# A change to a kernel

A Trainium2 kernel in raw Bass. Each change is traced through the code before it is run; then its result is given, and at the end why.

## The inputs

From the reference program:

~~~python
kernel_name = 'mk_prb_d2_jaxref_r8_e65a12'
~~~

The reference program's inputs, by name, type and shape:

~~~text
L0_attn_hidden_states: float32 [4, 256, 256]
L0_attn_q_a_w: float32 [192, 256]
L0_attn_q_a_ln_w: float32 [192]
L0_attn_q_a_ln_b: float32 [192]
L0_attn_q_b_w: float32 [2048, 192]
L0_attn_q_rope_w: float32 [1024, 192]
L0_attn_kv_a_w: float32 [128, 256]
L0_attn_kv_a_ln_w: float32 [64]
L0_attn_kv_a_ln_b: float32 [64]
L0_attn_kv_b_w: float32 [4096, 64]
L0_attn_o_w: float32 [256, 2048]
L0_ffn_w_norm: float32 [256]
L0_ffn_w_router: float32 [256, 32]
L0_ffn_w_gate: float32 [32, 256, 176]
L0_ffn_w_up: float32 [32, 256, 176]
L0_ffn_w_down: float32 [32, 176, 256]
L0_ffn_sw_gate: float32 [256, 704]
L0_ffn_sw_up: float32 [256, 704]
L0_ffn_sw_down: float32 [704, 256]
L0_ffn_w_shared_gate: float32 [256, 1]
L1_attn_Wq: float32 [256, 256]
L1_attn_Wk: float32 [256, 256]
L1_attn_Wv: float32 [256, 256]
L1_attn_Wo: float32 [256, 256]
L1_attn_o_norm_w: float32 [16]
L1_ffn_Wg: float32 [8, 256]
L1_ffn_W1: float32 [896, 256]
L1_ffn_W2: float32 [256, 896]
L1_ffn_W3: float32 [896, 256]
L1_ffn_A1: float32 [8, 32, 256]
L1_ffn_B1: float32 [8, 896, 32]
L1_ffn_A2: float32 [8, 32, 896]
L1_ffn_B2: float32 [8, 256, 32]
L1_ffn_A3: float32 [8, 32, 256]
L1_ffn_B3: float32 [8, 896, 32]
~~~

## The kernel

This version passes the check below. Parts that the changes do not touch are left out, as marked.

~~~python
from contextlib import ExitStack
import numpy as np
import concourse.bass as bass
from concourse import mybir
F32 = mybir.dt.float32
F32R = mybir.dt.float32r
BF16 = mybir.dt.bfloat16
U32 = mybir.dt.uint32
ALU = mybir.AluOpType
ACT = mybir.ActivationFunctionType
AX = mybir.AxisListType
P = 128
B, S, D = 4, 256, 256
TOK = B * S
NT = TOK // P
QT = S // P
KD = D // P
H0, QL, KVL, DN, DR, DV = 16, 192, 64, 128, 64, 128
PAIRS = H0 // 2
UNITS = 2 * B
LATW = QL + KVL + 2 * DR
E0, TOPK0, F0, FS, CAP = 32, 4, 176, 704, 128
FH = F0 // 2
NF = -(-FS // P)
SETS = 2
EPP = 5
LOOPED = PAIRS - 2
TURNS = {(0, 0): 0, (1, 2): 1, (3, 1): 2, (4, 2): 3, (6, 1): 4}
GATES = {(0, 2): 0, (2, 1): 1, (4, 0): 2, (5, 2): 3, (7, 1): 4}
HIDDEN = {(0, 2): 0, (2, 1): 1, (4, 1): 2, (5, 2): 3, (7, 1): 4}
FIRST_ROWS, FIRST_GATE, FIRST_HIDDEN = (6, 1), (7, 1), (7, 1)
assert EPP * LOOPED == E0 - 2
H1, CHUNK, TOPK1 = 16, 32, 4
D1 = D // H1
NB = S // CHUNK
GROUPS = 8
HG = H1 // 2
F1, E1, R1 = 896, 8, 32
ER = E1 * R1
NF1 = F1 // P
CH = 512
BIG = 1e30
HUGE = 3e38
def columns(spec):
    at, out = 0, {}
    for name, n in spec:
        out[name] = (at, n)
        at += n
    return out, at
CF, CF_N = columns([("ident", P), ("q_even", S), ("q_odd", S), ("q_sin", S), ("k_cos", QT * DR), ("k_sin", QT * DR),
# ... lines 51 to 53 left out
CB, CB_N = columns([("ident", P), ("before", P), ("ones", P), ("causal", P)])
BC, BC_N = columns([("lat_w", QL + KVL), ("lat_b", QL + KVL), ("w_norm", D), ("o_norm", D1)])
SMALL = 2304
REGIONS = (SMALL, 4 * NT * D, 18432, 6672, 6400)
ROUNDED = 3 * 2 * TOK
SB_COLS = CF_N + BC_N + NT * D + sum(REGIONS)
def tables():
    cf = np.zeros((P, CF_N), np.float32)
    cb = np.zeros((P, CB_N), np.float32)
    def put(name, a):
        at, n = CF[name]
        cf[:, at:at + n] = np.asarray(a, np.float32).reshape(P, n)
    def putb(name, a):
        at, n = CB[name]
        cb[:, at:at + n] = a
# ... lines 69 to 82 left out
    put("iota", np.tile(np.arange(E0), (P, 1)))
# ... lines 84 to 87 left out
    put("sin1", np.concatenate([-s1, s1], -1).reshape(QT, P, D1).transpose(1, 0, 2))
    own = np.arange(S)[:, None] // CHUNK
    n = np.arange(NB)[None, :]
    def rows(a):
        return np.repeat(a.reshape(QT, P, 1, NB), H1, 2).transpose(1, 0, 2, 3)
# ... lines 93 to 95 left out
    put("later", np.tile(NB - 1 - np.arange(NB), (P, 1)))
    mine = (i[:, None] // D1 == np.arange(HG)[None, :]).astype(np.float32)
    put("head_mean", mine / CHUNK)
    put("head_scale", -mine * D1 ** -0.5)
    put("eps_norm", np.full((P, 1), 1e-5))
    putb("ident", np.eye(P))
    putb("before", i[:, None] < i[None, :])
    putb("ones", 1.0)
    putb("causal", np.where(i[None, :] > i[:, None], BIG, 0.0))
    return cf, cb.astype(mybir.dt.np(BF16))
def lay_out(a):
    f = {k: np.asarray(v) for k, v in a.items()}
    def tiles(w):
        return w.reshape(-1, P, w.shape[1]).transpose(1, 0, 2)
    def rep(*v):
        return np.tile(np.concatenate(v)[None, :], (P, 1))
    def swap(w):
        return np.concatenate([w[..., DR // 2:, :], w[..., :DR // 2, :]], -2)
# ... lines 114 to 148 left out
    def __init__(self, whole, at, n):
        self.whole, self.at, self.end = whole, at, at + n
    def take(self, *shape):
        n = int(np.prod(shape))
        assert self.at + n <= self.end, "the strip is full"
        ap = self.whole[:, self.at:self.at + n]
        self.at += n
        if len(shape) == 2:
            return ap.rearrange("p (a b) -> p a b", b=shape[1])
        if len(shape) == 3:
            return ap.rearrange("p (a b c) -> p a b c", b=shape[1], c=shape[2])
        return ap
    def take_b(self, *shape):
        n = int(np.prod(shape))
        ap = self.take(n // 2).bitcast(BF16)
        if len(shape) == 2:
            return ap.rearrange("p (a b) -> p a b", b=shape[1])
        if len(shape) == 3:
            return ap.rearrange("p (a b c) -> p a b c", b=shape[1], c=shape[2])
        return ap
def along(ap, *dims):
    for at, n in dims:
        ap = ap.unsqueeze(at)
        shape = list(ap.shape)
        shape[at] = n
        ap = ap.broadcast_to(shape)
    return ap
def at_least(eng, sem, n):
    if not isinstance(n, int) or n > 0:
        eng.wait_ge(sem, n)
def program(nc, t, y):
    ctx = ExitStack()
    with ctx:
        def sem(name):
            return ctx.enter_context(nc.semaphore(name))
        sb = ctx.enter_context(nc.sbuf_tensor("sb", [P, SB_COLS], F32))
        rd = ctx.enter_context(nc.sbuf_tensor("rounded", [P, ROUNDED], F32))
        cb = ctx.enter_context(nc.sbuf_tensor("cb", [P, CB_N], BF16))
        bank = [ctx.enter_context(nc.psum_tensor(f"bank{i}", [P, 512], F32)) for i in range(8)]
# ... lines 188 to 196 left out
        def strip(region):
            return Strip(region, 0, region.shape[1])
        def table(name, *shape):
            at, n = CF[name]
            ap = cf[:, at:at + n]
            if len(shape) == 2:
                return ap.rearrange("p (a b) -> p a b", b=shape[1])
            return ap
        def row(name):
            at, n = BC[name]
            return rows[:, at:at + n]
        def tableb(name):
            at, n = CB[name]
            return cb[:, at:at + n]
# ... lines 211 to 331 left out
        buf = nc.dram_tensor("expert_in", [E0 * CAP, D], F32).ap()
        res = nc.dram_tensor("expert_out", [E0 * CAP, D], F32).ap()
# ... lines 334 to 362 left out
            sem(n) for n in ("at_s", "at_min", "at_exp", "at_inv", "at_norm", "at_t", "at_tout", "at_pv", "at_ctx"))
        op_mm, op_add = sem("op_mm"), sem("op_add")
        l1_sd = sem("l1_sd")
        w3_in, b13_in, w2_in = sem("w3_in"), sem("b13_in"), sem("w2_in")
        qkv_mm, rope_mul, rope_add, v_out, qkT_mm, qkT_out = (
            sem(n) for n in ("qkv_mm", "rope_mul", "rope_add", "v_out", "qkT_mm", "qkT_out"))
        kmean_set, kmean_done, blk_mm, blk_step = (sem(n) for n in ("kmean_set", "kmean_done", "blk_mm", "blk_step"))
        blk_beats, blk_count, rest_beats, rest_count = (
            sem(n) for n in ("blk_beats", "blk_count", "rest_beats", "rest_count"))
        r1_step, r1_sub, r1_exp, r1_own, r1_share = (sem(n) for n in ("r1_step", "r1_sub", "r1_exp", "r1_own", "r1_share"))
        fill_mm, fill_out, step_mask, low_rank = (sem(n) for n in ("fill_mm", "fill_out", "step_mask", "low_rank"))
        bl_q, bl_bias, bl_s, bl_min, bl_exp, bl_inv, bl_t, bl_tout, bl_v, bl_o = (
            sem(n) for n in ("bl_q", "bl_bias", "bl_s", "bl_min", "bl_exp", "bl_inv", "bl_t", "bl_tout", "bl_v", "bl_o"))
        on_sq, on_step, on_sd, on_done = (sem(n) for n in ("on_sq", "on_step", "on_sd", "on_done"))
        f_mm, f_silu, f_h, f_x, f_x2, f_a2, f_am2, f_down = (
            sem(n) for n in ("f_mm", "f_silu", "f_h", "f_x", "f_x2", "f_a2", "f_am2", "f_down"))
        y_done, stored = sem("y_done"), sem("stored")
        def r(ap):
            return ap.bitcast(F32R)
        def merged(w):
            return w.rearrange("p (h c) -> p h c", h=2)[:, :, 0:DR]
        def rope(w):
            return w.rearrange("p (h c) -> p h c", h=2)[:, :, DR:3 * DR]
        def fills():
            out = [("low", j, h, c) for j in range(2) for h in range(2) for c in range(TOK // CH)]
            out += [("mask", k, h, c) for k in range(2) for h in range(2) for c in range(TOK // CH)]
            return out + [("share", k, 0, c) for k in range(2) for c in range(TOK // CH)]
        def turn_bank(g):
            return g % 4 if g < 8 else (2 if g < 12 else 6) + g % 2
        def uses():
            out = [(0, 0)]
            for f in range(1, NF1):
                out += [(f, 0), (f - 1, 1)]
            return out + [(NF1 - 1, 1)]
        first_heads, rest_heads = slice(0, QT * H1), slice(QT * H1, NT * H1)
        def compare(eng, heads, beats, step, d):
            eng.tensor_tensor(beats[d - 1], score_blk[:, heads, 0:NB - d], score_blk[:, heads, d:NB], ALU.is_ge)\
                .then_inc(step, 1)
        def count(eng, heads, beats, compared, step):
            ranks = rank.rearrange("p t (h n) -> p (t h) n", n=NB)[:, heads, :]
            for d in range(1, NB):
                eng.wait_ge(compared, d)
                eng.tensor_tensor(ranks[:, :, d:NB], ranks[:, :, d:NB], beats[d - 1], ALU.add).then_inc(step, 1)
                eng.wait_ge(step, 2 * d - 1)
                eng.tensor_tensor(ranks[:, :, 0:NB - d], ranks[:, :, 0:NB - d], beats[d - 1], ALU.subtract)\
                    .then_inc(step, 1)
                eng.wait_ge(step, 2 * d)
        block = ctx.enter_context(nc.Block())
        @block.sync
        def _(sp):
            x_t = t["x"].rearrange("(t p) d -> p t d", p=P)
            for i in range(4):
                sp.dma_start(acc[:, 2 * i:2 * i + 2, :], x_t[:, 2 * i:2 * i + 2, :]).then_inc(x_in[i], 16)
            sp.dma_start(cf, t["consts"]).then_inc(cf_in, 16)
            sp.dma_start(rows, t["rows"]).then_inc(rows_in, 16)
# ... lines 418 to 422 left out
            def expert_gate_up(e, s):
                sp.dma_start(w_gu[s], t["w_gate_up"][bass.ds(e, 1)].rearrange("o p k n -> p (o k) n"))\
                    .then_inc(ew_in[s], 16)
            def expert_down(e, s):
                sp.dma_start(w_dn[s][0:FH], t["w_down"][bass.ds(e, 1)].rearrange("o p k n -> p (o k) n"))\
                    .then_inc(ed_in[s], 16)
            def expert_rows(e, s):
                sp.dma_start(xe[:, s, :], buf[bass.ds(e * CAP, CAP), :]).then_inc(eb_in[s], 16)
# ... lines 431 to 435 left out
            def pair_weights(p, i):
                rows_r = t["w_rope"][bass.ds(p, 1)].rearrange("o l g c -> l (o g c)")
                sp.dma_start(w_pair[i], t["w_pair"][bass.ds(p, 1)].rearrange("o p n -> p (o n)")).then_inc(pair_in[i], 16)
                sp.dma_start(rope_raw[i][:, 0, :], rows_r[0:P]).then_inc(pair_in[i], 16)
                for a in (0, QL - P):
                    sp.dma_start(rope_raw[i][a:a + QL - P, 1, :], rows_r[P:QL]).then_inc(pair_in[i], 16)
# ... lines 442 to 447 left out
            def next_experts(base, odd):
                for j in range(EPP):
                    e, s = base + j, (odd + j) % SETS
                    sp.wait_ge(ex_g, e + 1)
                    expert_rows(e + SETS, s)
                    expert_gate_up(e + SETS, s)
                    sp.wait_ge(ex_done, e + 1)
                    expert_down(e + SETS, s)
# ... lines 456 to 472 left out
            sp.dma_start(b13, t["b13"]).then_inc(b13_in, 16)
            sp.wait_ge(bl_q, GROUPS * HG)
            sp.wait_ge(bl_s, GROUPS * HG)
            for dst, name in ((w2, "w2"), (a2, "a2"), (b2, "b2")):
                sp.dma_start(dst, t[name]).then_inc(w2_in, 16)
# ... lines 478 to 482 left out
        def _(pool):
# ... lines 484 to 487 left out
            for u in range(2 * NF):
                pool.wait_ge(sh_act, 2 * u + 2)
                pool.tensor_tensor(hT[:, u // 2, (u % 2) * CH:(u % 2 + 1) * CH], sgate[:, u % 2, :], sup[:, u % 2, :],
                                   ALU.mult).then_inc(sh_h, 1)
            def split_rope(i, before):
                pool.wait_ge(pair_in[i], 64 * before + 64)
                nothing = zeros.rearrange("p (g c) -> p g c", g=2)
                for k, hi, lo in ((0, w_hi[i], w_lo[i]), (1, w_rhi[i], w_rlo[i])):
                    raw = rope_raw[i][:, k, :].rearrange("p (g c) -> p g c", g=2)
                    pool.tensor_tensor(r(rope(hi)), raw, nothing, ALU.add).then_inc(rope_split, 1)
                for n, (k, hi, lo) in enumerate(((0, w_hi[i], w_lo[i]), (1, w_rhi[i], w_rlo[i]))):
                    raw = rope_raw[i][:, k, :].rearrange("p (g c) -> p g c", g=2)
                    pool.wait_ge(rope_split, 4 * (2 * before + i) + 1 + n)
                    pool.tensor_tensor(r(rope(lo)), raw, rope(hi), ALU.subtract).then_inc(rope_split, 1)
            for p in range(2):
# ... lines 503 to 509 left out
            pool.sem_inc(ye_free, SETS)
            def store(e, s, before):
                pool.wait_ge(ex_y, e + 1)
                pool.dma_start(res[bass.ds(e * CAP, CAP), :], ye[:, s, :]).then_inc(y_stored[s], 16)
                pool.wait_ge(y_stored[s], 16 * before + 16)
                pool.sem_inc(ye_free, 1)
            with pool.Fori(0, LOOPED // 2) as i:
# ... lines 517 to 546 left out
        def _(act):
# ... lines 548 to 551 left out
            def turned_copy(g, dst):
                act.wait_ge(turned, g + 1)
                act.activation(dst[:, :, (g % 4) * 2 * P:(g % 4 + 1) * 2 * P],
                               bank[turn_bank(g)][:, :].rearrange("p (k n) -> p k n", k=KD), ACT.Copy)\
                    .then_inc(turned_out, 1)
# ... lines 557 to 574 left out
            def expert_tanh(e, s):
                act.wait_ge(ex_g, e + 1)
                act.activation(e_act[0:FH, s], bank[1][0:FH, 0:2 * P].rearrange("p (f n) -> p f n", f=2), ACT.Tanh,
                               scale=0.5).then_inc(ex_act, 1)
            def experts_in(u, base, odd, count=EPP):
                for place in range(3):
                    j = GATES.get((u, place), count)
                    if j < count:
                        expert_tanh(base + j + 1, (odd + j + 1) % 2)
            def unit(p, u):
                g = UNITS * p + u
                copy_probsT(act, g - 3, (u - 3) % 4)
                act.wait_ge(at_min, g + 1)
                at_least(act, at_t, g - 3)
                for q in range(QT):
                    act.activation(probs[:, u % 4, q, :], bank[3 + u % 2][:, q * S:(q + 1) * S], ACT.Exp, scale=-1.0,
                                   bias=row_min[:, u % 4, q:q + 1], accum_out=row_sum[:, u % 4, q:q + 1])\
                        .then_inc(at_exp, 1)
            def copy_probsT(act, g, slot):
                if isinstance(g, int) and g < 0:
                    return
                act.wait_ge(at_t, g + 1)
                at_least(act, at_pv, g - 1)
                act.activation(probsT[:, slot % 2], bank[5 + slot % 2][:, :].rearrange("p (a b) -> p a b", a=QT), ACT.Copy)\
                    .then_inc(at_tout, 1)
# ... lines 600 to 611 left out
                copy_probsT(act, g, g % 4)
            act.wait_ge(cf_in, 16)
            for i in range(NT):
                act.wait_ge(ln_mv, NT + i + 1)
                act.activation(sd[:, i:i + 1], mv[:, i, 1:2], ACT.Sqrt, bias=table("eps_norm")).then_inc(l1_sd, 1)
                if i in (3, 5, 7):
                    turned_copy(8 + (i - 3) // 2, x1T)
            for i in range(NT):
                if i == 4:
                    turned_copy(11, x1T)
                act.wait_ge(qkv_mm, i + 1)
                src = bank[5 + 2 * (i % 2)]
                act.activation(v_tok[:, i, :], src[:, 0:D], ACT.Copy)
                act.activation(logit1[:, i, :], src[:, D:D + E1], ACT.Copy).then_inc(v_out, 1)
            for i in range(NT):
                act.wait_ge(qkT_mm, i + 1)
                act.activation(qkT[:, :, i * P:(i + 1) * P], bank[i % 4][:, :].rearrange("p (a n) -> p a n", a=4), ACT.Copy)\
                    .then_inc(qkT_out, 1)
            act.wait_ge(r1_sub, 1)
            act.activation(expo1, logit1, ACT.Exp).then_inc(r1_exp, 1)
            for n, (what, j, h, c) in enumerate(fills()):
                act.wait_ge(fill_mm, n + 1)
                cols = slice(c * CH, (c + 1) * CH)
                dst = {"low": am_step[j][:, h, cols], "mask": r((first_maskT, second_maskT)[j][:, h, cols]),
                       "share": shareT[:, j, cols]}[what]
                act.activation(dst, bank[4 + n % 4][:, :], ACT.Copy).then_inc(fill_out, 1)
            def unit1(g, u):
                copy_probs1T(g - 2, (u - 2) % HG)
                act.wait_ge(bl_min, 2 * g + 2)
                at_least(act, bl_t, g - 3)
                at_least(act, bl_inv, g - 3)
                for q, (a, b) in enumerate(((0, P), (P, 3 * P))):
                    act.activation(probs1[:, u % 4, a:b], masked[:, u % 4, a:b], ACT.Exp, scale=-1.0,
                                   bias=row_min[:, u % 4, q:q + 1], accum_out=row_sum[:, u % 4, q:q + 1])\
                        .then_inc(bl_exp, 1)
            def copy_probs1T(g, u):
                if isinstance(g, int) and g < 0:
                    return
                act.wait_ge(bl_t, g + 1)
                at_least(act, bl_v, g - 1)
                act.activation(probs1T[:, u % 2, :], bank[5 + u % 2][:, 0:3 * P], ACT.Copy).then_inc(bl_tout, 1)
            for u in range(HG):
                unit1(u, u)
            with act.Fori(0, GROUPS // 2 - 1) as i:
                for k in range(2):
                    for u in range(HG):
                        unit1(HG * (2 * i + 1 + k) + u, u)
            for u in range(HG):
                unit1(HG * (GROUPS - 1) + u, u)
            for g in range(GROUPS * HG - 2, GROUPS * HG):
                copy_probs1T(g, g % HG)
            act.wait_ge(bl_o, GROUPS * HG)
            act.activation(squares, o_tok.rearrange("p t (h d) -> p (t h) d", d=D1), ACT.Square).then_inc(on_sq, 1)
            act.wait_ge(on_step, 2)
            act.activation(o_sd, o_var, ACT.Sqrt).then_inc(on_sd, 1)
            m = 0
            for c in range(TOK // CH):
                for n, (f, k) in enumerate(uses()):
                    act.wait_ge(f_mm, m + 1)
                    at_least(act, f_x, m - 1)
                    act.activation(f_act[:, m % 2, :], bank[2 * (f % 3)][:, :], ACT.Silu).then_inc(f_silu, 1)
                    m += 1
                    if c == 0 and n == 4:
                        for g in range(12, 16):
                            turned_copy(g, oT)
        @block.vector
        def _(dve):
            for i in range(NT):
                dve.wait_ge(x_in[i // 2], 16)
                dve.bn_stats(stats[:, i, :], acc[:, i, :]).then_inc(ln_stats, 1)
            for i in range(NT):
                dve.wait_ge(ln_stats, i + 1)
                dve.bn_aggr(mv[:, i, :], stats[:, i, :]).then_inc(ln_mv, 1)
            dve.wait_ge(ln_mv, NT)
            dve.tensor_scalar(var, mv[:, :, 1], 1e-5, None, ALU.add).then_inc(ln_var, 1)
            dve.wait_ge(ln_sd, 1)
            dve.reciprocal(rstd, sd).then_inc(ln_rstd, 1)
# ... lines 689 to 813 left out
            def rows_out(s):
                dve.tensor_copy(xeT[s], bank[1][:, 0:KD * P].rearrange("p (k n) -> p k n", k=KD)).then_inc(ex_tout, 1)
            def results_out(e, s, rows):
                dve.wait_ge(ex_done, e + 1)
                dve.wait_ge(ye_free, e + 1)
                dve.tensor_copy(ye[:, s, :], bank[1][:, KD * P:KD * P + D]).then_inc(ex_y, 1)
                if rows:
                    rows_out(1 - s)
            def hidden(e, s):
                dve.wait_ge(ex_act, e + 1)
                gate_up = bank[1][0:FH, :].rearrange("p (j f n) -> p j f n", j=2, f=2)
                dve.scalar_tensor_tensor(e_gu[0:FH, s], e_act[0:FH, s], 1.0, gate_up[:, 0], ALU.add, ALU.mult)\
                    .then_inc(ex_gu, 1)
                dve.wait_ge(ex_gu, e + 1)
                dve.scalar_tensor_tensor(e_hid[0:FH, s], e_gu[0:FH, s], 0.5, gate_up[:, 1], ALU.mult, ALU.mult)\
                    .then_inc(ex_h, 1)
            def experts_in(u, place, base, odd, count=EPP):
                j = TURNS.get((u, place), EPP)
                if j <= count and j < EPP:
                    results_out(base + j, (odd + j) % 2, j < count)
                j = HIDDEN.get((u, place), count)
                if j < count:
                    hidden(base + j + 1, (odd + j + 1) % 2)
            def effective_qk(p, i):
                dve.wait_ge(at_m, 2 * p + 1)
                at_least(dve, at_q, 6 * (p - 1))
                m = bank[0][:, :].rearrange("p (h k n) -> p h k n", h=2, k=2)[:, :, :, 0:KVL]
                for k, hi in ((0, w_hi[i]), (1, w_rhi[i])):
                    dve.tensor_copy(r(merged(hi)), m[:, :, k]).then_inc(at_split, 1)
                for k, hi, lo in ((0, w_hi[i], w_lo[i]), (1, w_rhi[i], w_rlo[i])):
                    dve.wait_ge(at_split, 2 * p + 1 + k)
                    ins = dve.tensor_tensor(r(merged(lo)), m[:, :, k], merged(hi), ALU.subtract)
                ins.then_inc(at_eff, 1)
            def effective_vo(p, where):
                dve.wait_ge(at_m, 2 * p + 2)
                for h in range(2):
                    rows_h = slice(h * KVL, (h + 1) * KVL)
                    ins = dve.tensor_copy(w_vo[rows_h, bass.ds(p, 1), :], where[rows_h, h * D:(h + 1) * D].unsqueeze(1))
                ins.then_inc(at_eff, 1)
# ... lines 853 to 868 left out
            def minimum(g, u):
                dve.wait_ge(at_s, g + 1)
                at_least(dve, at_exp, 2 * g - 6)
                dve.tensor_reduce(row_min[:, u % 4, :], bank[3 + u % 2][:, :].rearrange("p (q n) -> p q n", q=QT),
                                  AX.X, ALU.min).then_inc(at_min, 1)
            def normalise(g, u):
                dve.wait_ge(at_exp, 2 * g + 2)
                dve.reciprocal(row_inv[:, u % 4, :], row_sum[:, u % 4, :]).then_inc(at_inv, 1)
                dve.wait_ge(at_inv, g + 1)
                for q in range(QT):
                    ins = dve.tensor_scalar(probs[:, u % 4, q, :], probs[:, u % 4, q, :], row_inv[:, u % 4, q:q + 1], None,
                                            ALU.mult)
                ins.then_inc(at_norm, 1)
            def context(g, p, u):
                dve.wait_ge(at_pv, g + 1)
                b, h = u // 2, u % 2
                dve.tensor_copy(ctxT[h * KVL:(h + 1) * KVL, bass.ds(p, 1), b * S:(b + 1) * S],
                                bank[2 + 5 * h][0:KVL, 0:S].unsqueeze(1)).then_inc(at_ctx, 1)
# ... lines 887 to 904 left out
            def first_expert(u, place):
                if (u, place) == FIRST_ROWS:
                    dve.wait_ge(ex_t, 1)
                    rows_out(0)
                if (u, place) == FIRST_HIDDEN:
                    hidden(0, 0)
# ... lines 911 to 920 left out
            G = PAIRS * UNITS
# ... lines 922 to 925 left out
            def normal1(i):
                dve.wait_ge(l1_sd, i + 1)
                dve.reciprocal(rstd[:, i:i + 1], sd[:, i:i + 1]).then_inc(ln_rstd, 1)
                dve.wait_ge(ln_rstd, i + 2)
                dve.tensor_scalar(xn1[:, i, :], acc[:, i, :], mv[:, i, 0:1], rstd[:, i:i + 1], ALU.subtract, ALU.mult)\
                    .then_inc(xn_done, 1)
# ... lines 932 to 967 left out
            dve.wait_ge(qkT_out, NT)
            dve.tensor_reduce(kblock, qkT[:, 2:4, :].rearrange("p k (n c) -> p k n c", c=CHUNK), AX.X, ALU.add)\
                .then_inc(kmean_done, 1)
            dve.wait_ge(kmean_done, 1)
# ... lines 972 to 1014 left out
                compare(dve, first_heads, beats_first, blk_beats, d)
            count(dve, first_heads, beats_first, blk_beats, blk_count)
            def own_queries(G, b, k, u):
                at_least(dve, bl_s, HG * (G - 1))
                dve.tensor_scalar(q_head[k][:, u, :], qkT[:, k, bass.ds(b * S, S)], table("head_scale")[:, u:u + 1], None,
                                  ALU.mult).then_inc(bl_q, 1)
            def own_bias(G, b, k):
                at_least(dve, bl_min, 2 * HG * (G - 1))
                if not (isinstance(b, int) and b == 0):
                    dve.wait_ge(rest_count, 2 * (NB - 1))
                half = slice(k * HG * NB, (k + 1) * HG * NB)
                dve.tensor_scalar(bias_g[:, k], rank[:, bass.ds(QT * b, QT), half], TOPK1 - 0.5, BIG, ALU.is_gt, ALU.mult)\
                    .then_inc(bl_bias, 1)
                dve.wait_ge(bl_bias, 2 * G + 1)
                by_head = bias_g[:, k].rearrange("p q (u n) -> p q u n", n=NB)
                dve.tensor_tensor(by_head, by_head,
                                  along(table("future", QT, NB), (2, HG)), ALU.max)\
                    .then_inc(bl_bias, 1)
            def masked_minimum(g, G, k, u, meanwhile):
                dve.wait_ge(bl_s, g + 1)
                dve.wait_ge(bl_bias, 2 * G + 2)
                at_least(dve, bl_exp, 2 * g - 6)
                meanwhile()
                for q, (a, b) in enumerate(((0, P), (P, 3 * P))):
                    n = (b - a) // CHUNK
                    dve.tensor_tensor_reduce(
                        masked[:, u % 4, a:b].rearrange("p (n c) -> p n c", c=CHUNK),
                        bank[3 + u % 2][:, a:b].rearrange("p (n c) -> p n c", c=CHUNK),
                        along(bias_g[:, k, q, u * NB:u * NB + n], (2, CHUNK)), 1.0, HUGE, ALU.add, ALU.min,
                        row_min[:, u % 4, q:q + 1]).then_inc(bl_min, 1)
            def inverse(g, u):
                dve.wait_ge(bl_exp, 2 * g + 2)
                at_least(dve, bl_o, g - 3)
                dve.reciprocal(row_inv[:, u % 4, :], row_sum[:, u % 4, :]).then_inc(bl_inv, 1)
            def head_out(g, b, k, u):
                dve.wait_ge(bl_v, g + 1)
                dve.wait_ge(bl_inv, g + 1)
                h = (k * HG + u) * D1
                dve.tensor_tensor(o_tok[:, bass.ds(QT * b, QT), h:h + D1],
                                  bank[2 + 5 * (u % 2)][:, 0:2 * P].rearrange("p (q n) -> p q n", q=QT)[:, :, u * D1:(u + 1) * D1],
                                  along(row_inv[:, u % 4, :], (2, D1)), ALU.mult).then_inc(bl_o, 1)
            def group(G, b, k, before, after):
                if after is not None:
                    own_bias(G + 1, after, 1 - k)
                for u in range(HG):
                    g = HG * G + u
                    masked_minimum(g, G, k, u, lambda: own_queries(G + 1, after, 1 - k, u) if after is not None else None)
                    if u >= 4:
                        head_out(g - 4, b, k, u - 4)
                    elif before is not None:
                        head_out(g - 4, before, 1 - k, u + 4)
                    if u >= 2 or before is not None:
                        inverse(g - 2, (u - 2) % HG)
                    if before is None and u < NB - 1:
                        compare(dve, rest_heads, beats_rest, rest_beats, u + 1)
            own_bias(0, 0, 0)
            for u in range(HG):
                own_queries(0, 0, 0, u)
            group(0, 0, 0, None, 0)
            with dve.Fori(0, GROUPS // 2 - 1) as i:
                group(2 * i + 1, i, 1, i, i + 1)
                group(2 * i + 2, i + 1, 0, i, i + 1)
            group(GROUPS - 1, B - 1, 1, B - 1, None)
            G = GROUPS * HG
            inverse(G - 2, HG - 2)
            inverse(G - 1, HG - 1)
            for g in range(G - 4, G):
                head_out(g, B - 1, 1, g % HG)
            o_heads = o_tok.rearrange("p t (h d) -> p (t h) d", d=D1)
            o_var_f, o_inv_f = o_var.rearrange("p t h -> p (t h)"), o_inv.rearrange("p t h -> p (t h)")
            dve.wait_ge(on_sq, 1)
            dve.tensor_reduce(o_var_f, squares, AX.X, ALU.add).then_inc(on_step, 1)
            dve.wait_ge(on_step, 1)
            dve.tensor_scalar(o_var, o_var, 1.0 / D1, 1e-6, ALU.mult, ALU.add).then_inc(on_step, 1)
            dve.wait_ge(on_sd, 1)
            dve.reciprocal(o_inv, o_sd).then_inc(on_step, 1)
            dve.wait_ge(on_step, 3)
            dve.tensor_tensor(o_heads, o_heads, along(o_inv_f, (2, D1)), ALU.mult).then_inc(on_step, 1)
            dve.wait_ge(on_step, 4)
            dve.tensor_tensor(o_heads, o_heads, along(row("o_norm"), (1, NT * H1)), ALU.mult).then_inc(on_done, 2)
            m = 0
            for c in range(TOK // CH):
                cols = slice(c * CH, (c + 1) * CH)
                for f, k in uses():
                    dve.wait_ge(f_silu, m + 1)
                    dve.tensor_tensor(f_act[:, m % 2, :], f_act[:, m % 2, :], bank[2 * (f % 3) + 1][:, :], ALU.mult)\
                        .then_inc(f_h, 1)
                    dve.wait_ge(f_h, m + 1)
                    if k == 0:
                        at_least(dve, f_a2, c)
                        dve.tensor_tensor(h_first[:, f, :], f_act[:, m % 2, :], shareT[:, 0, cols], ALU.mult)\
                            .then_inc(f_x, 1)
                    else:
                        at_least(dve, f_down, 4 * c)
                        dve.tensor_tensor(h_both[:, f, :], f_act[:, m % 2, :], shareT[:, 1, cols], ALU.mult)\
# ... lines 1110 to 1126 left out
        def _(pe):
            def turn(g, src, ready):
                pe.wait_ge(ready, 2 * (g % 4) + 2)
                at_least(pe, turned_out, g - 3)
                for k in range(KD):
                    for i in range(2):
                        mm = pe.transpose(bank[g % 4][:, (2 * k + i) * P:(2 * k + i + 1) * P],
                                          src[:, 2 * (g % 4) + i, k * P:(k + 1) * P], ident)
                mm.then_inc(turned, 1)
# ... lines 1136 to 1155 left out
            def shared_up(u):
                f, c = u // 2, u % 2
                at_least(pe, sh_act, 2 * u - 2)
                for j in range(2):
                    for k in range(KD):
                        mm = pe.matmul(bank[2 * (u % 2) + j][:, :],
                                       sw_up[:, k, (j * NF + f) * P:(j * NF + f + 1) * P],
                                       x2T[:, k, c * CH:(c + 1) * CH], start=(k == 0), stop=(k == KD - 1))
                mm.then_inc(sh_mm, 1)
            def latents_turn(i):
                at_least(pe, latT_out, 5 * (i - 1))
                dst = bank[4 + i % 2][:, :].rearrange("p (a n) -> p a n", a=4)
                pe.transpose(dst[:, 0, :], lat[:, i, 0:P], ident)
                pe.transpose(dst[:, 1, :], kv_tok[:, i, 0:2 * KVL], ident)
                pe.transpose(dst[:, 2, :], kv_tok[:, i, KVL:3 * KVL], ident)
                pe.transpose(dst[:, 3, :], lat[:, i, P:QL + QL - P], ident).then_inc(latT_mm, 1)
            pe.wait_ge(up_in, 16)
            for u in range(2 * NF):
# ... lines 1174 to 1177 left out
                if u == 7:
                    pe.wait_ge(rt_mask, 1)
                    pe.wait_ge(cb_in, 16)
                    pe.matmul(bank[6][:, 0:NT * E0], tableb("before"), maskb.rearrange("p t e -> p (t e)"),
                              start=True, stop=False, skip_group_check=True)
                    for i in range(NT - 1):
# ... lines 1184 to 1190 left out
            for i in range(NT):
# ... lines 1192 to 1195 left out
                mm.then_inc(sh_down, 1)
            def rows_turn(s, before):
                pe.wait_ge(eb_in[s], 16 * before + 16)
                for k in range(KD):
                    mm = pe.transpose(bank[1][:, k * P:(k + 1) * P], xe[:, s, k * P:(k + 1) * P], ident)
                return mm
            def gate_up(e, s, before):
                pe.wait_ge(ex_tout, e + 1)
                pe.wait_ge(ew_in[s], 16 * before + 16)
                for j in range(4):
                    for k in range(KD):
                        mm = pe.matmul(bank[1][0:FH, j * P:(j + 1) * P], w_gu[s][:, k, j * FH:(j + 1) * FH],
                                       xeT[s][:, k, :], start=(k == 0), stop=(k == KD - 1))
                mm.then_inc(ex_g, 1)
            def down(e, s, before):
                pe.wait_ge(ed_in[s], 16 * before + 16)
                for f in range(2):
                    mm = pe.matmul(bank[1][:, KD * P:KD * P + D], e_hid[0:FH, s, f, :], w_dn[s][0:FH, f, :],
                                   start=(f == 0), stop=(f == 1))
                mm.then_inc(ex_done, 1)
            def experts_in(u, place, base, before, odd, count=EPP):
                j = TURNS.get((u, place), EPP)
                if j <= count and j < EPP:
                    pe.wait_ge(ex_h, base + j + 1)
                    if j < count:
                        rows_turn((odd + j + 1) % 2, before + (odd + j + 1) // 2)
                    down(base + j, (odd + j) % 2, before + (odd + j) // 2)
                j = GATES.get((u, place), count)
                if j < count:
                    gate_up(base + j + 1, (odd + j + 1) % 2, before + (odd + j + 1) // 2)
            def first_expert(u, place):
                if (u, place) == FIRST_ROWS:
                    rows_turn(0, 0).then_inc(ex_t, 1)
                if (u, place) == FIRST_GATE:
                    gate_up(0, 0, 0)
            def merge_qk(p, i, turn_):
                pe.wait_ge(pair_in[i], 64 * turn_ + 64)
                at_least(pe, at_qrope, 6 * p)
                for h in range(2):
                    for k in range(2):
                        mm = pe.matmul(bank[0][:, (2 * h + k) * P:(2 * h + k + 1) * P], w_q[i][:, h, k * P:(k + 1) * P],
                                       w_vk[i][:, h, KVL:3 * KVL], start=True, stop=True)
                mm.then_inc(at_m, 1)
            def merge_vo(p, i, where):
                for h in range(2):
                    mm = pe.matmul(where[:, h * D:(h + 1) * D], w_vk[i][:, h, h * KVL:h * KVL + 2 * KVL], w_o[i][:, h, :],
                                   start=True, stop=True)
                mm.then_inc(at_m, 1)
            def project(p, m, i, where):
                c, part = m // 3, (2, 0, 1)[m % 3]
                if m == 0:
                    pe.wait_ge(rope_split, 4 * p + 4)
                half, cols = slice(c * CH, (c + 1) * CH), slice(part * P, (part + 1) * P)
                terms = ((w_hi, q_hi), (w_hi, q_lo), (w_lo, q_hi), (w_rhi, q_rest), (w_rlo, q_rest))
                for n, (w, q) in enumerate(terms):
                    mm = pe.matmul(where[:, :], r(w[i][:, cols]), r(q[:, half]), start=(n == 0), stop=(n == len(terms) - 1))
                mm.then_inc(at_q, 1)
            def scores(g, p, u, i):
                b, h = u // 2, u % 2
                pe.wait_ge(at_qe, 4 * p + 2 * (b // 2) + 2)
                at_least(pe, at_exp, 2 * g - 2)
                for q in range(QT):
                    mm = pe.matmul(bank[3 + u % 2][:, q * S:(q + 1) * S],
                                   qb[i][:, h, b * S + q * P:b * S + (q + 1) * P], keys[:, h, b * S:(b + 1) * S],
                                   start=True, stop=True)
                mm.then_inc(at_s, 1)
            def probs_turn(g, u):
                pe.wait_ge(at_norm, g + 1)
                at_least(pe, at_tout, g - 1)
                dst = bank[5 + u % 2][:, :].rearrange("p (k n) -> p k n", k=QT)
                for k in range(QT):
                    for q in range(QT):
                        mm = pe.transpose(dst[:, k, q * P:(q + 1) * P], probs[:, u % 4, q, k * P:(k + 1) * P], ident)
                mm.then_inc(at_t, 1)
            def values(g, u):
                b, h = u // 2, u % 2
                pe.wait_ge(at_tout, g + 1)
                at_least(pe, at_ctx, g - 1)
                for k in range(QT):
                    mm = pe.matmul(bank[2 + 5 * h][0:KVL, 0:S], kv_tok[:, QT * b + k, 0:KVL],
                                   probsT[:, u % 2, k, :], start=(k == 0), stop=(k == QT - 1))
                mm.then_inc(at_pv, 1)
# ... lines 1278 to 1314 left out
            G = PAIRS * UNITS
# ... lines 1316 to 1320 left out
            def turn1(g, src, ready, n):
                pe.wait_ge(ready, n)
                at_least(pe, turned_out, g - 1)
                for k in range(KD):
                    for i in range(2):
                        mm = pe.transpose(bank[turn_bank(g)][:, (2 * k + i) * P:(2 * k + i + 1) * P],
                                          src[:, 2 * (g % 4) + i, k * P:(k + 1) * P], ident)
                mm.then_inc(turned, 1)
# ... lines 1329 to 1358 left out
            pe.wait_ge(v_out, NT)
            for n, (what, j, h, c) in enumerate(fills()):
                if n == 4:
                    pe.wait_ge(kmean_done, 1 + KD * HG)
                    for i in range(NT):
                        for k in range(KD):
                            mm = pe.matmul(bank[i // 4][:, (i % 4) * P:(i % 4 + 1) * P], qkT[:, k, i * P:(i + 1) * P],
                                           kmean[:, k, i // QT, :], start=(k == 0), stop=(k == KD - 1))
                        mm.then_inc(blk_mm, 1)
                at_least(pe, fill_out, n - 3)
                dst = bank[4 + n % 4]
                if what == "low":
                    for k in range(KD):
                        mm = pe.matmul(dst[:, :], a13[:, k, j * ER + h * P:j * ER + (h + 1) * P],
                                       x1T[:, k, c * CH:(c + 1) * CH], start=(k == 0), stop=(k == KD - 1))
                elif what == "mask":
                    pe.wait_ge(r1_own, NT * j + 4 * c + 4)
                    for i in range(4):
                        mm = pe.matmul(dst[:, i * P:(i + 1) * P], expert_of[j][:, 4 * c + i, h * P:(h + 1) * P], identb,
                                       start=True, stop=True)
                else:
                    pe.wait_ge(r1_share, 4 * (n - 16) + 4)
                    for i in range(4):
                        mm = pe.transpose(dst[:, i * P:(i + 1) * P], share_rep[:, 4 * (n - 16) + i, :], ident)
                mm.then_inc(fill_mm, 1)
            def scores1(g, b, k, u):
                pe.wait_ge(bl_q, g + 1)
                at_least(pe, bl_min, 2 * g - 2)
                dst = bank[3 + u % 2]
                keys = qkT[:, 2 + k, bass.ds(b * S, S)]
                pe.matmul(dst[:, 0:P], q_head[k][:, u, 0:P], qkT[:, 2 + k, bass.ds(b * S, P)], start=True, stop=False,
                          skip_group_check=True)
                pe.matmul(dst[:, 0:P], identb, tableb("causal"), start=False, stop=True, skip_group_check=True)
                pe.matmul(dst[:, P:3 * P], q_head[k][:, u, P:S], keys, start=True, stop=False, skip_group_check=True)
                pe.matmul(dst[:, 2 * P:3 * P], identb, tableb("causal"), start=False, stop=True, skip_group_check=True)\
                    .then_inc(bl_s, 1)
            def probs1_turn(g, u):
                pe.wait_ge(bl_exp, 2 * g + 2)
                at_least(pe, bl_tout, g - 1)
                for j in range(3):
                    mm = pe.transpose(bank[5 + u % 2][:, j * P:(j + 1) * P], probs1[:, u % 4, j * P:(j + 1) * P], ident)
                mm.then_inc(bl_t, 1)
            def values1(g, b, k, u):
                pe.wait_ge(bl_tout, g + 1)
                at_least(pe, bl_o, g - 1)
                dst = bank[2 + 5 * (u % 2)]
                v = [v_tok[:, bass.ds(QT * b + j, 1), k * P:(k + 1) * P].rearrange("p o n -> p (o n)") for j in range(QT)]
                pe.matmul(dst[:, 0:P], probs1T[:, u % 2, 0:P], v[0], start=True, stop=True)
                pe.matmul(dst[:, P:2 * P], probs1T[:, u % 2, P:2 * P], v[0], start=True, stop=False)
                pe.matmul(dst[:, P:2 * P], probs1T[:, u % 2, 2 * P:3 * P], v[1], start=False, stop=True).then_inc(bl_v, 1)
            def group(G, b, k, before):
                for u in range(HG):
                    g = HG * G + u
                    scores1(g, b, k, u)
                    if u >= 2:
                        probs1_turn(g - 2, u - 2)
                    elif before is not None:
                        probs1_turn(g - 2, u + HG - 2)
                    if u >= 3:
                        values1(g - 3, b, k, u - 3)
                    elif before is not None:
                        values1(g - 3, before, 1 - k, u + HG - 3)
            pe.wait_ge(fill_out, len(fills()))
            group(0, 0, 0, None)
            with pe.Fori(0, GROUPS // 2 - 1) as i:
                group(2 * i + 1, i, 1, i)
                group(2 * i + 2, i + 1, 0, i)
            group(GROUPS - 1, B - 1, 1, B - 1)
            G = GROUPS * HG
            probs1_turn(G - 2, HG - 2)
            values1(G - 3, B - 1, 1, HG - 3)
            probs1_turn(G - 1, HG - 1)
            values1(G - 2, B - 1, 1, HG - 2)
            values1(G - 1, B - 1, 1, HG - 1)
            def hidden1(f, c, m):
                at_least(pe, f_h, m)
                for j in range(2):
                    dst, a = bank[2 * (f % 3) + j], j * F1 + f * P
                    for k in range(KD):
                        pe.matmul(dst[:, :], w13[:, k, a:a + P], x1T[:, k, c * CH:(c + 1) * CH], start=(k == 0), stop=False,
                                  skip_group_check=True)
                    for h in range(2):
                        mm = pe.matmul(dst[:, :], b13[:, h, a:a + P], am_first[j][:, h, c * CH:(c + 1) * CH],
                                       start=False, stop=(h == 1), skip_group_check=True)
                mm.then_inc(f_mm, 1)
            def hidden2(f, c, m):
                pe.wait_ge(f_h, m)
                for j in range(2):
                    dst, a = bank[2 * (f % 3) + j], j * F1 + f * P
                    for h in range(2):
                        mm = pe.matmul(dst[:, :], b13[:, h, a:a + P], am_step[j][:, h, c * CH:(c + 1) * CH],
                                       start=False, stop=(h == 1), skip_group_check=True)
                mm.then_inc(f_mm, 1)
            pe.wait_ge(low_rank, 4)
            pe.wait_ge(b13_in, 16)
            pe.wait_ge(bl_o, GROUPS * HG)
            m = 0
            for c in range(TOK // CH):
                if c:
                    pe.wait_ge(y_done, 4 * c)
                done = {}
# ... lines 1460 to 1491 left out
def kernel(**inputs):
    import concourse.bacc as bacc
    from concourse.bass_utils import run_bass_kernel_spmd
    arrays = lay_out(inputs)
    nc = bacc.Bacc("TRN2", target_bir_lowering=False, num_devices=1)
    t = {name: nc.dram_tensor(f"in_{name}", a.shape, mybir.dt.from_np(a.dtype), kind="ExternalInput").ap()
         for name, a in arrays.items()}
    y = nc.dram_tensor("out", (TOK, D), F32, kind="ExternalOutput").ap()
    program(nc, t, y)
    r = run_bass_kernel_spmd(nc, [{f"in_{name}": a for name, a in arrays.items()}], core_ids=[0])
    return r.results[0]["out"].reshape(B, S, D)
~~~

## The check

Each version is built for the chip and then run in the instruction-level simulator with its race detector on. The run must end, and the outputs must be finite and agree with the reference within bounds. A version can fail by a data race, a semaphore race, a deadlock, NaN or inf, wrong values, a read of memory that it has not written, or a refusal by the build. The simulator fills memory that was never written with NaN and refuses most reads of bytes that still belong to an earlier tile.

## Change 1, to the kernel above

~~~diff
--- before.py
+++ after.py
@@ -387,6 +387,7 @@
             out = [("low", j, h, c) for j in range(2) for h in range(2) for c in range(TOK // CH)]
             out += [("mask", k, h, c) for k in range(2) for h in range(2) for c in range(TOK // CH)]
             return out + [("share", k, 0, c) for k in range(2) for c in range(TOK // CH)]
+        score_bank = [bank[i] for i in (3, 4, 0, 1)]
         def turn_bank(g):
             return g % 4 if g < 8 else (2 if g < 12 else 6) + g % 2
         def uses():
@@ -636,7 +637,7 @@
                        "share": shareT[:, j, cols]}[what]
                 act.activation(dst, bank[4 + n % 4][:, :], ACT.Copy).then_inc(fill_out, 1)
             def unit1(g, u):
-                copy_probs1T(g - 2, (u - 2) % HG)
+                copy_probs1T(g - 3, (u - 3) % HG)
                 act.wait_ge(bl_min, 2 * g + 2)
                 at_least(act, bl_t, g - 3)
                 at_least(act, bl_inv, g - 3)
@@ -658,7 +659,7 @@
                         unit1(HG * (2 * i + 1 + k) + u, u)
             for u in range(HG):
                 unit1(HG * (GROUPS - 1) + u, u)
-            for g in range(GROUPS * HG - 2, GROUPS * HG):
+            for g in range(GROUPS * HG - 3, GROUPS * HG):
                 copy_probs1T(g, g % HG)
             act.wait_ge(bl_o, GROUPS * HG)
             act.activation(squares, o_tok.rearrange("p t (h d) -> p (t h) d", d=D1), ACT.Square).then_inc(on_sq, 1)
@@ -1039,7 +1040,7 @@
                     n = (b - a) // CHUNK
                     dve.tensor_tensor_reduce(
                         masked[:, u % 4, a:b].rearrange("p (n c) -> p n c", c=CHUNK),
-                        bank[3 + u % 2][:, a:b].rearrange("p (n c) -> p n c", c=CHUNK),
+                        score_bank[u % 4][:, a:b].rearrange("p (n c) -> p n c", c=CHUNK),
                         along(bias_g[:, k, q, u * NB:u * NB + n], (2, CHUNK)), 1.0, HUGE, ALU.add, ALU.min,
                         row_min[:, u % 4, q:q + 1]).then_inc(bl_min, 1)
             def inverse(g, u):
@@ -1059,10 +1060,10 @@
                 for u in range(HG):
                     g = HG * G + u
                     masked_minimum(g, G, k, u, lambda: own_queries(G + 1, after, 1 - k, u) if after is not None else None)
-                    if u >= 4:
-                        head_out(g - 4, b, k, u - 4)
+                    if u >= 5:
+                        head_out(g - 5, b, k, u - 5)
                     elif before is not None:
-                        head_out(g - 4, before, 1 - k, u + 4)
+                        head_out(g - 5, before, 1 - k, u + HG - 5)
                     if u >= 2 or before is not None:
                         inverse(g - 2, (u - 2) % HG)
                     if before is None and u < NB - 1:
@@ -1078,7 +1079,7 @@
             G = GROUPS * HG
             inverse(G - 2, HG - 2)
             inverse(G - 1, HG - 1)
-            for g in range(G - 4, G):
+            for g in range(G - 5, G):
                 head_out(g, B - 1, 1, g % HG)
             o_heads = o_tok.rearrange("p t (h d) -> p (t h) d", d=D1)
             o_var_f, o_inv_f = o_var.rearrange("p t h -> p (t h)"), o_inv.rearrange("p t h -> p (t h)")
@@ -1383,8 +1384,8 @@
                 mm.then_inc(fill_mm, 1)
             def scores1(g, b, k, u):
                 pe.wait_ge(bl_q, g + 1)
-                at_least(pe, bl_min, 2 * g - 2)
-                dst = bank[3 + u % 2]
+                at_least(pe, bl_min, 2 * g - 6)
+                dst = score_bank[u % 4]
                 keys = qkT[:, 2 + k, bass.ds(b * S, S)]
                 pe.matmul(dst[:, 0:P], q_head[k][:, u, 0:P], qkT[:, 2 + k, bass.ds(b * S, P)], start=True, stop=False,
                           skip_group_check=True)
@@ -1410,14 +1411,14 @@
                 for u in range(HG):
                     g = HG * G + u
                     scores1(g, b, k, u)
-                    if u >= 2:
-                        probs1_turn(g - 2, u - 2)
+                    if u >= 3:
+                        probs1_turn(g - 3, u - 3)
                     elif before is not None:
-                        probs1_turn(g - 2, u + HG - 2)
-                    if u >= 3:
-                        values1(g - 3, b, k, u - 3)
+                        probs1_turn(g - 3, u + HG - 3)
+                    if u >= 4:
+                        values1(g - 4, b, k, u - 4)
                     elif before is not None:
-                        values1(g - 3, before, 1 - k, u + HG - 3)
+                        values1(g - 4, before, 1 - k, u + HG - 4)
             pe.wait_ge(fill_out, len(fills()))
             group(0, 0, 0, None)
             with pe.Fori(0, GROUPS // 2 - 1) as i:
@@ -1425,11 +1426,10 @@
                 group(2 * i + 2, i + 1, 0, i)
             group(GROUPS - 1, B - 1, 1, B - 1)
             G = GROUPS * HG
-            probs1_turn(G - 2, HG - 2)
-            values1(G - 3, B - 1, 1, HG - 3)
-            probs1_turn(G - 1, HG - 1)
-            values1(G - 2, B - 1, 1, HG - 2)
-            values1(G - 1, B - 1, 1, HG - 1)
+            for g in range(G, G + 4):
+                if g < G + 3:
+                    probs1_turn(g - 3, (g - 3) % HG)
+                values1(g - 4, B - 1, 1, (g - 4) % HG)
             def hidden1(f, c, m):
                 at_least(pe, f_h, m)
                 for j in range(2):
~~~

### Trace

1. The diff in order.
   - It adds `score_bank` = banks 3, 4, 0, 1.
   - ACT `unit1` copies transposed probabilities three units back, and its tail becomes three copies (`bl_t`, `bl_v`, `bl_tout`, banks 5/6, `probs1T`).
   - DVE `masked_minimum` reads `score_bank[u % 4]`.
   - DVE `group` runs `head_out` five units back (`bl_o`, banks 2/7, `row_inv`), and its tail loop starts at G-5.
   - PE `scores1` waits `bl_min` at 2g-6 and writes `score_bank[u % 4]`.
   - PE `group` transposes three units back and runs values four back. Its tail is a loop over four trips.

2. Score banks. `scores1(g)` overwrites the bank used by g-4 after `at_least(pe, bl_min, 2 * g - 6)`. `bl_min` rises twice a unit, so 2(g-4)+2 = 2g-6 means both reduces of g-4 have completed. For g=4 that is 2, and for g=63 it is 120. HG=8 is a multiple of 4, so `u % 4` equals g mod 4 on both engines. The shapes are unchanged and each bank holds 512 columns, of which 384 are used.

3. Are banks 0 and 1 free when g=2 and g=3 first write them? The block-score matmuls wrote `bank[i // 4]`, i=0..7, which are banks 0 and 1, earlier on the PE queue. Their readers fall in the partly omitted DVE stretch. `scores1(2)` waits `bl_q` 3, and `own_queries(0,0,0,u)` follows `count(dve, first_heads, ...)`, whose comparisons need `score_blk`. The line that copies bank 1 is not printed, so this rests on an unseen line and nothing is claimed against it. After the attention, `hidden1` takes banks 0 and 1 only after `pe.wait_ge(bl_o, GROUPS * HG)`.

4. ACT at unit g. `copy_probs1T(g-3)` waits `bl_t` g-2 and `bl_v` g-4. The latter means values(g-5), the last reader of that `probs1T` slot, is done. `(u-3) % HG` has the parity of g-3. For g=0..2 the integer guard skips the copy. In the Fori the smallest g-3 is 8-3 = 5, which is valid. The exp then needs `bl_t` g-3 (transposes through g-4), which frees `probs1[g % 4]`, and `bl_inv` g-3, which frees `row_sum`. These hold under the new lag.

5. PE at step g. `probs1_turn(g-3)` waits `bl_exp` 2g-4 and `bl_tout` g-4, so copy(g-5) has emptied its bank 5/6. `values1(g-4)` waits `bl_tout` g-3 and `bl_o` g-5, so head_out(g-6) has left bank 2 or 7. The group-crossing arguments `u + HG - 3` and `u + HG - 4` give units 5..7 and 4..7 of the previous group, with `before` and `1 - k` belonging to it.

6. Can the steady state lock? Take g=20, which is middle group 2, u=4.
   - DVE minimum(20) needs scores(20), which needs minimum(16) and follows values(15) on PE step 19.
   - values(15) needs copy(15) at ACT unit 18, which needs transpose(15) at PE step 18, which needs exp(15).
   - DVE head_out(15) needs values(15) and inverse(15), the latter issued at step 17.
   - DVE inverse(18) needs exp(18) and `bl_o` 15; head_out(15) has just taken the count to 16.
   Every dependency points to earlier work, so no cycle appears here.

7. `row_inv` reuse. inverse(g-2) writes slot (g-2)%4, last read by head_out(g-6), and the wait in `inverse` is `at_least(dve, bl_o, g - 3)`. With argument g-2 this is g-5, reached one step earlier. At step g, head_out(g-5) reads slot (g-1)%4, a different slot that inverse(g-1) overwrites only at step g+1. Within groups the wait is therefore satisfied and the data is safe.

8. Count `bl_o` over the DVE queue. Group 0 has `before` None, so head_out runs for u=5,6,7 only: units 0, 1, 2, three increments. Groups 1 to 7 each run eight, because u<5 takes the `elif` arm: 56. After `group(GROUPS - 1, ...)`, `bl_o` can reach 59, with head_out(58) the last. At the last step, g=63, head_out(63-5) = head_out(58) agrees.

9. The DVE tail has G = 64. `inverse(G - 2, HG - 2)` is inverse(62): it waits `bl_exp` 126 and `bl_o` 59, which is met. `inverse(G - 1, HG - 1)` is inverse(63): it waits `bl_exp` 128 and `bl_o` 60. Could anything supply the sixtieth increment? `bl_o` is incremented in `head_out` alone among the printed lines, and PE's wait for `GROUPS * HG` = 64 matches 64 head_outs exactly. head_out(59), the sixtieth, is the first trip of `for g in range(G - 5, G)`, which stands after inverse(63) in the same DVE program. The wait is therefore ahead of its own only producer.

10. Does the wait hold the queue? `dve.wait_ge` is an instruction in the engine's single in-order stream, and the Trainium skill states that each engine has its own instruction stream and that the VectorE queue is strict FIFO. DVE stops there. Before the change, head_out ran four units back, so group 7 ended with head_out(59), a count of 60, and the same wait passed. The shift by one removed exactly that increment.

11. The rest of the tail. PE's loop issues transposes 61, 62, 63 and values 60 to 63 with units 5..7 and 4..7. values1(61) waits `bl_o` 60, so PE also stops, and ACT stops in copy_probs1T(63): it needs `bl_v` 62, the count that values(61) would bring. `act.wait_ge(bl_o, 64)` and the PE feed-forward wait can never be met.

12. Weighing. Steps 2 and 4 to 7 close on their waits; step 3 leaves one unseen reader of bank 1, a possibility only. Step 9 is certain on every schedule: DVE waits for `bl_o` 60 while its own later instruction is the one that would raise it from 59. The forecast is a hang at the end of the second attention, whether found at build or in the run.

Verdict before the run: it deadlocks (chance of passing: 2 in 100).

### Result

The version deadlocked.

~~~text
DeadlockException: Deadlock detected!
simulate(): machine quiescent with 18 timeline(s) still parked — deadlock:
  Core 0: DVE waits for an instruction of its own.
  The program has branches, so an instruction said to be still to come may never run.
  Core 0: DVE is stuck at I-4233 (Reciprocal, kernel.py:1049): bl_o (Sem236) is 59 and must be >= 60. DVE I-4236 (TensorTensor, kernel.py:1054) would add 1, but comes 2 instructions after this wait, on the same engine; 4 more instructions would add to it.
  Core 0: PE is stuck at I-6846 (Matmult, kernel.py:1407): bl_o (Sem236) is 59 and must be >= 60. DVE I-4236 (TensorTensor, kernel.py:1054) would add 1, but comes 2 instructions after I-4233, where DVE is stuck; 4 more instructions would add to it.
  Core 0: PL is stuck at I-7266 (EventSemaphore, just after kernel.py:546): barrier_Pool_Activation_PE_DVE_SP_gather (Sem96) is 0 and must be >= 4. SP I-7263 (Drain, just after kernel.py:481) would add 1, but comes 9 instructions after I-424, where SP is stuck; 3 more instructions would add to it.
  Core 0: ACT is stuck at I-1853 (EventSemaphore, just before kernel.py:653): bl_t (Sem233) is 63 and must be >= 64. PE I-6853 (Matmult, kernel.p
~~~

## Trying a fix

Step 9 found this: DVE's `Reciprocal` at line 1049 is `inverse(63)`, stuck with `bl_o` at 59 of 60; line 1054's `head_out(59)` follows it. PE lacks the same count; ACT's entry is cut. The tail must run `head_out(G - 5)` before the inverses.

~~~diff
--- before.py
+++ after.py
@@ -1078,7 +1078,8 @@
             group(GROUPS - 1, B - 1, 1, B - 1, None)
             G = GROUPS * HG
+            head_out(G - 5, B - 1, 1, HG - 5)
             inverse(G - 2, HG - 2)
             inverse(G - 1, HG - 1)
-            for g in range(G - 5, G):
+            for g in range(G - 4, G):
                 head_out(g, B - 1, 1, g % HG)
             o_heads = o_tok.rearrange("p t (h d) -> p (t h) d", d=D1)
~~~

`head_out(59)` needs `bl_v` 60 from PE's step 63 and `bl_inv` 60 from DVE's step 61, so it raises `bl_o` to 60 before `inverse(63)`. Four more calls bring 64, and the PE and ACT tails then close. Slot 3 of `row_inv` is read before it is rewritten. What remains is the unprinted reader of bank 1 and any buffer that the SP loads after `bl_s` 64 overlay; both are likely safe. Chance of passing: 88 in 100.

The patched version passed the check.

The run confirms that the tail drains and nothing behind the hang fails the check; the patched version was not run on a chip. The patch cures the fault and keeps the longer lag and four score banks. "before the inverses" asks too much: `inverse(G - 2, HG - 2)` already passes, so `head_out(G - 5)` is needed only ahead of `inverse(G - 1, HG - 1)`. The earlier place keeps the order of `group`. The forecast's two remaining risks were guesses at left-out lines.

## Why change 1 failed

The deciding rule, from the code, is that a wait may not precede its only producer on one in-order stream; the Trainium skill gives VectorE a strict FIFO queue. Before the change the lag of four protected these lines: `group` itself issued every `head_out` that the two tail inverses wait for. A chip would hang too, since the skill lists unsatisfiable semaphore waits as a cause of hangs; that is not run.

The trace in hindsight. The forecast before the first run was right. Step 9 decided it, resting on the count in step 8; both recount correctly.

Step 11 is false in one place: "ACT stops in copy_probs1T(63): it needs `bl_v` 62". `copy_probs1T` waits `bl_t` g + 1 first. PE's tail issues transposes 61 and 62 and stops in `values1(61)` ahead of transpose 63, so `bl_t` stays at 63 and ACT parks wanting 64, as the message prints. The `bl_v` wait is never reached.

Step 3 rested on left-out lines for the readers of banks 0 and 1. The patched version keeps `score_bank` and passed, so the simulator found no race there.

To carry over. When a pipeline stage's lag is lengthened, recount the semaphore at the end of the last group and check each drain instruction's wait against the increments that can come before it; of those on its own engine, only the ones issued earlier count. The drain must keep the steady loop's order of producer and waiter wherever the wait needs that increment.
